# Message phase: the pairwise reduction of the basis terms is split anew between GpSimd and VectorE, with deeper buffers and the closing adds interleaved with the per-tile products

A Trainium2 kernel in raw Bass, reviewed for correctness before it was run.

## The reference

~~~python
import numpy as np
import jax
import jax.numpy as jnp
def _softmax(x, axis=-1):
    return jax.nn.softmax(x, axis=axis)
def _gelu(x):
    return jax.nn.gelu(x, approximate=True)
def _silu(x):
    return jax.nn.silu(x)
def _sigmoid(x):
    return jax.nn.sigmoid(x)
def _layernorm(x, axis=-1, eps=1e-05):
    m = jnp.mean(x, axis=axis, keepdims=True)
    v = jnp.var(x, axis=axis, keepdims=True)
    return (x - m) / jnp.sqrt(v + eps)
def _scatter_add(tgt, idx, src, axis=0):
    return tgt.at[idx].add(src)
def _segment_sum(src, seg, n):
    return jax.ops.segment_sum(src, seg, n)
kernel_name = 'mk_gnn_resnorm_d4_gnn_r32_0d95a0'
def setup_inputs(seed: int=0):
    np.random.seed(seed)
    _w = jnp.asarray
    def _rec_inputs():
        import jax
        import jax.numpy as jnp
        _gk = jax.random.key(seed)
        x = -0.000202 + 1 * jax.random.normal(jax.random.fold_in(_gk, 1), (50000, 128), jnp.float32)
        src = jax.random.randint(jax.random.fold_in(_gk, 2), (50000,), 0, 50000, jnp.int32)
        dst = jax.random.randint(jax.random.fold_in(_gk, 3), (50000,), 0, 50000, jnp.int32)
        _o = jnp.argsort(dst, stable=True)
        src = src[_o]
        dst = dst[_o]
        edge_attr_32 = -1.78115e-05 + 1.00007 * jax.random.normal(jax.random.fold_in(_gk, 11), (50000, 32), jnp.float32)
        edge_attr_32_n2 = -1.78115e-05 + 1.00007 * jax.random.normal(jax.random.fold_in(_gk, 12), (50000, 32), jnp.float32)
        edge_type_16 = jax.random.randint(jax.random.fold_in(_gk, 14), (50000,), 0, 16, jnp.int32)
        return (x, src, dst, edge_attr_32, edge_attr_32_n2, edge_type_16)
    x, src, dst, edge_attr_32, edge_attr_32_n2, edge_type_16 = _rec_inputs()
    def _L0_gnn_setup():
        import jax, jax.numpy as jnp
        import numpy as np
        N_NODES = 50000
        N_EDGES = 25000
        D = 128
        LN_EPS = 1e-05
        key = jax.random.key(seed)
        ks = jax.random.split(key, 8)
        h = jax.random.normal(ks[0], (N_NODES, D), dtype=jnp.float32)
        edge_index = jax.random.randint(ks[1], (2, N_EDGES), 0, N_NODES, dtype=jnp.int32)
        s = 1.0 / np.sqrt(D)
        W1 = jax.random.uniform(ks[2], (D, D), jnp.float32, -s, s)
        b1 = jax.random.uniform(ks[3], (D,), jnp.float32, -s, s)
        W2 = jax.random.uniform(ks[4], (D, D), jnp.float32, -s, s)
        b2 = jax.random.uniform(ks[5], (D,), jnp.float32, -s, s)
        eps = jnp.zeros((), jnp.float32)
        gamma = jnp.ones((D,), jnp.float32)
        beta = jnp.zeros((D,), jnp.float32)
        return {'h': h, 'edge_index': edge_index, 'eps': eps, 'W1': W1, 'b1': b1, 'W2': W2, 'b2': b2, 'gamma': gamma, 'beta': beta}
    _L0_gnn_all = _L0_gnn_setup()
    _L0_gnn_in = {k: v for k, v in _L0_gnn_all.items() if k in ('eps', 'W1', 'b1', 'W2', 'b2', 'gamma', 'beta')}
    del _L0_gnn_all
    def _L1_gnn_setup():
        import jax, jax.numpy as jnp
        import numpy as np
        N_NODES = 3125
        def gcn_conv(x, edge_index, W, b):
            N = x.shape[0]
            loop = jnp.arange(N, dtype=edge_index.dtype)
            src = jnp.concatenate([edge_index[0], loop])
            dst = jnp.concatenate([edge_index[1], loop])
            deg = jax.ops.segment_sum(jnp.ones_like(dst, dtype=x.dtype), dst, num_segments=N)
            dinv = jnp.where(deg > 0, jax.lax.rsqrt(deg), 0.0)
            norm = dinv[src] * dinv[dst]
            h = x @ W
            msg = h[src] * norm[:, None]
            out = jax.ops.segment_sum(msg, dst, num_segments=N)
            return out + b
        key = jax.random.key(seed)
        k1, k2, k3, k4 = jax.random.split(key, 4)
        x = jax.random.normal(k1, (N_NODES, 128), dtype=jnp.float32)
        edge_index = jax.random.randint(k2, (2, 18750), 0, N_NODES, dtype=jnp.int64)
        W1 = jax.random.normal(k3, (128, 256), dtype=jnp.float32) * (1.0 / np.sqrt(128))
        b1 = jnp.zeros((256,), dtype=jnp.float32)
        W2 = jax.random.normal(k4, (256, 128), dtype=jnp.float32) * (1.0 / np.sqrt(256))
        b2 = jnp.zeros((128,), dtype=jnp.float32)
        return {'x': x, 'edge_index': edge_index, 'W1': W1, 'b1': b1, 'W2': W2, 'b2': b2}
    _L1_gnn_all = _L1_gnn_setup()
    _L1_gnn_in = {k: v for k, v in _L1_gnn_all.items() if k in ('W1', 'b1', 'W2', 'b2')}
    del _L1_gnn_all
    def _L2_gnn_setup():
        import jax, jax.numpy as jnp
        import numpy as np
        N_NODES = 50000
        D_FEAT = 128
        N_EDGES = 18750
        ALPHA = 0.1
        def _appnp_k1(x, edge_index):
            n = x.shape[0]
            loops = jnp.arange(n, dtype=edge_index.dtype)
            src = jnp.concatenate([edge_index[0], loops])
            dst = jnp.concatenate([edge_index[1], loops])
            ones = jnp.ones(src.shape[0], dtype=x.dtype)
            deg = jax.ops.segment_sum(ones, dst, num_segments=n)
            dinv = jnp.where(deg > 0, jax.lax.rsqrt(deg), 0.0)
            norm = dinv[src] * dinv[dst]
            agg = jax.ops.segment_sum(x[src] * norm[:, None], dst, num_segments=n)
            return (1.0 - ALPHA) * agg + ALPHA * x
        key = jax.random.key(seed)
        k1, k2 = jax.random.split(key)
        x = jax.random.normal(k1, (N_NODES, D_FEAT), dtype=jnp.float32)
        edge_index = jax.random.randint(k2, (2, N_EDGES), 0, N_NODES, dtype=jnp.int64)
        return {'x': x, 'edge_index': edge_index}
    _L2_gnn_all = _L2_gnn_setup()
    _L2_gnn_in = {k: v for k, v in _L2_gnn_all.items() if k in ()}
    del _L2_gnn_all
    def _L3_gnn_setup():
        import jax, jax.numpy as jnp
        import numpy as np
        N = 50000
        E = 12500
        D_NODE = 128
        D_EDGE = 32
        D_OUT = 128
        R = 16
        B = 8
        key = jax.random.key(seed)
        ks = jax.random.split(key, 12)
        s = 0.05
        return {'vfts': jax.random.normal(ks[0], (N, D_NODE), dtype=jnp.float32), 'adjs': jax.random.randint(ks[1], (2, E), 0, N, dtype=jnp.int32), 'rels': jax.random.randint(ks[2], (E,), 0, R, dtype=jnp.int32), 'embed_rels': jax.random.normal(ks[3], (E, D_EDGE), dtype=jnp.float32), 'embed_rels_target': jax.random.normal(ks[4], (E, D_EDGE), dtype=jnp.float32), 'weight': jax.random.normal(ks[5], (B, D_NODE, D_OUT), dtype=jnp.float32) * s, 'comp': jax.random.normal(ks[6], (R, B), dtype=jnp.float32) * s, 'attn_w1': jax.random.normal(ks[7], (2 * D_NODE + 2 * D_EDGE, D_OUT), dtype=jnp.float32) * s, 'attn_b1': jnp.zeros((D_OUT,), dtype=jnp.float32), 'attn_w2': jax.random.normal(ks[8], (D_OUT, 1), dtype=jnp.float32) * s, 'attn_b2': jnp.zeros((1,), dtype=jnp.float32), 'update': jax.random.normal(ks[9], (D_NODE, D_OUT), dtype=jnp.float32) * s}
    _L3_gnn_all = _L3_gnn_setup()
    _L3_gnn_in = {k: v for k, v in _L3_gnn_all.items() if k in ('weight', 'comp', 'attn_w1', 'attn_b1', 'attn_w2', 'attn_b2', 'update')}
    del _L3_gnn_all
    return {'x': x, 'src': src, 'dst': dst, 'edge_attr_32': edge_attr_32, 'edge_attr_32_n2': edge_attr_32_n2, 'edge_type_16': edge_type_16, 'L0_gnn_eps': _L0_gnn_in['eps'], 'L0_gnn_W1': _L0_gnn_in['W1'], 'L0_gnn_b1': _L0_gnn_in['b1'], 'L0_gnn_W2': _L0_gnn_in['W2'], 'L0_gnn_b2': _L0_gnn_in['b2'], 'L0_gnn_gamma': _L0_gnn_in['gamma'], 'L0_gnn_beta': _L0_gnn_in['beta'], 'L1_gnn_W1': _L1_gnn_in['W1'], 'L1_gnn_b1': _L1_gnn_in['b1'], 'L1_gnn_W2': _L1_gnn_in['W2'], 'L1_gnn_b2': _L1_gnn_in['b2'], 'L3_gnn_weight': _L3_gnn_in['weight'], 'L3_gnn_comp': _L3_gnn_in['comp'], 'L3_gnn_attn_w1': _L3_gnn_in['attn_w1'], 'L3_gnn_attn_b1': _L3_gnn_in['attn_b1'], 'L3_gnn_attn_w2': _L3_gnn_in['attn_w2'], 'L3_gnn_attn_b2': _L3_gnn_in['attn_b2'], 'L3_gnn_update': _L3_gnn_in['update']}
def reference(x, src, dst, edge_attr_32, edge_attr_32_n2, edge_type_16, L0_gnn_eps, L0_gnn_W1, L0_gnn_b1, L0_gnn_W2, L0_gnn_b2, L0_gnn_gamma, L0_gnn_beta, L1_gnn_W1, L1_gnn_b1, L1_gnn_W2, L1_gnn_b2, L3_gnn_weight, L3_gnn_comp, L3_gnn_attn_w1, L3_gnn_attn_b1, L3_gnn_attn_w2, L3_gnn_attn_b2, L3_gnn_update):
    import jax
    import jax.numpy as jnp
    def _L0_gnn_ref(h, edge_index, eps, W1, b1, W2, b2, gamma, beta):
        import jax, jax.numpy as jnp
        import numpy as np
        N_NODES = 50000
        N_EDGES = 25000
        D = 128
        LN_EPS = 1e-05
        src, dst = (edge_index[0], edge_index[1])
        agg = jax.ops.segment_sum(h[src], dst, num_segments=h.shape[0])
        z = (1.0 + eps) * h + agg
        z = jax.nn.relu(z @ W1 + b1) @ W2 + b2
        r = z + h
        mu = jnp.mean(r, axis=-1, keepdims=True)
        var = jnp.mean((r - mu) ** 2, axis=-1, keepdims=True)
        ln = (r - mu) * jax.lax.rsqrt(var + LN_EPS) * gamma + beta
        return jax.nn.relu(ln)
    def _L1_gnn_ref(x, edge_index, W1, b1, W2, b2):
        import jax, jax.numpy as jnp
        import numpy as np
        N_NODES = 3125
        def gcn_conv(x, edge_index, W, b):
            N = x.shape[0]
            loop = jnp.arange(N, dtype=edge_index.dtype)
            src = jnp.concatenate([edge_index[0], loop])
            dst = jnp.concatenate([edge_index[1], loop])
            deg = jax.ops.segment_sum(jnp.ones_like(dst, dtype=x.dtype), dst, num_segments=N)
            dinv = jnp.where(deg > 0, jax.lax.rsqrt(deg), 0.0)
            norm = dinv[src] * dinv[dst]
            h = x @ W
            msg = h[src] * norm[:, None]
            out = jax.ops.segment_sum(msg, dst, num_segments=N)
            return out + b
        h = jax.nn.relu(gcn_conv(x, edge_index, W1, b1))
        h = jax.nn.relu(gcn_conv(h, edge_index, W2, b2))
        return h
    def _L2_gnn_ref(x, edge_index):
        import jax, jax.numpy as jnp
        import numpy as np
        N_NODES = 50000
        D_FEAT = 128
        N_EDGES = 18750
        ALPHA = 0.1
        def _appnp_k1(x, edge_index):
            n = x.shape[0]
            loops = jnp.arange(n, dtype=edge_index.dtype)
            src = jnp.concatenate([edge_index[0], loops])
            dst = jnp.concatenate([edge_index[1], loops])
            ones = jnp.ones(src.shape[0], dtype=x.dtype)
            deg = jax.ops.segment_sum(ones, dst, num_segments=n)
            dinv = jnp.where(deg > 0, jax.lax.rsqrt(deg), 0.0)
            norm = dinv[src] * dinv[dst]
            agg = jax.ops.segment_sum(x[src] * norm[:, None], dst, num_segments=n)
            return (1.0 - ALPHA) * agg + ALPHA * x
        h = _appnp_k1(x, edge_index)
        return x + jax.nn.relu(h)
    def _L3_gnn_ref(vfts, adjs, rels, embed_rels, embed_rels_target, weight, comp, attn_w1, attn_b1, attn_w2, attn_b2, update):
        import jax, jax.numpy as jnp
        import numpy as np
        N = 50000
        E = 12500
        D_NODE = 128
        D_EDGE = 32
        D_OUT = 128
        R = 16
        B = 8
        src, dst = (adjs[0], adjs[1])
        erps = jnp.concatenate((vfts[src], vfts[dst], embed_rels, embed_rels_target), axis=1)
        h = jax.nn.relu(erps @ attn_w1 + attn_b1)
        alphas = jax.nn.sigmoid(h @ attn_w2 + attn_b2)
        w_rel = (comp @ weight.reshape(B, D_NODE * D_OUT)).reshape(R, D_NODE, D_OUT)
        srcs_dense = jnp.einsum('nd,rdo->rno', vfts, w_rel)
        srcs = alphas[rels] * srcs_dense[rels, src]
        vrps = jnp.zeros((vfts.shape[0], D_OUT), dtype=vfts.dtype)
        vrps = vrps.at[dst].add(srcs)
        dsts = vfts @ update
        vrps = vrps.at[dst].add(dsts[dst])
        return jax.nn.relu(vrps)
    edge_index = jnp.stack([src, dst])
    x = _layernorm(x + _L0_gnn_ref(x, edge_index, L0_gnn_eps, L0_gnn_W1, L0_gnn_b1, L0_gnn_W2, L0_gnn_b2, L0_gnn_gamma, L0_gnn_beta), axis=-1)
    x = _layernorm(x + _L1_gnn_ref(x, edge_index, L1_gnn_W1, L1_gnn_b1, L1_gnn_W2, L1_gnn_b2), axis=-1)
    x = _layernorm(x + _L2_gnn_ref(x, edge_index), axis=-1)
    x = _layernorm(x + _L3_gnn_ref(x, edge_index, edge_type_16, edge_attr_32, edge_attr_32_n2, L3_gnn_weight, L3_gnn_comp, L3_gnn_attn_w1, L3_gnn_attn_b1, L3_gnn_attn_w2, L3_gnn_attn_b2, L3_gnn_update), axis=-1)
    return x
_drawn_inputs = setup_inputs
def setup_inputs(seed=0):
    import zlib
    import numpy as np
    out = dict(_drawn_inputs(seed))
    spreads = {'L0_gnn_gamma': (1.0, 0.2),
     'L0_gnn_beta': (0.0, 0.1),
     'L1_gnn_b1': (0.0, 0.1),
     'L1_gnn_b2': (0.0, 0.1),
     'L3_gnn_attn_b1': (0.0, 2.0)}
    factors = {'edge_attr_32': 23.673,
     'edge_attr_32_n2': 8.0,
     'L0_gnn_b1': 5.406,
     'L3_gnn_attn_w1': 8.0,
     'L3_gnn_attn_w2': 8.0}
    for name, (base, spread) in spreads.items():
        noise = np.random.default_rng([zlib.crc32(name.encode()), seed]).standard_normal(out[name].shape)
        drawn = base * np.exp(spread * noise) if base else spread * noise
        out[name] = jnp.asarray(drawn.astype(out[name].dtype))
    for name, factor in factors.items():
        out[name] = (out[name] * factor).astype(out[name].dtype)
    return out
~~~

## The kernel before

This version passed the check below.

Parts that the change does not touch are left out, as marked.

~~~python
from contextlib import ExitStack
import concourse.bass as bass
from concourse import mybir
F32 = mybir.dt.float32
I32 = mybir.dt.int32
ALU = mybir.AluOpType
ACT = mybir.ActivationFunctionType
AX = mybir.AxisListType
P = 128
G = 4
WIN = 3
RING = 8
UNROLL = 8
HEAD = 10
LAG_LO, LAG_HI = 1, 2
FAR = float(1 << 20)
LN_EPS = 1e-5
def build(nc, x, src, dst, ea1, ea2, etype, eps, W1, b1, W2, b2, gamma, beta,
          cW1, cb1, cW2, cb2, rel_w, comp, aw1, ab1, aw2, ab2, update, out):
    N, D = x.shape
    E = src.shape[0]
    R, B = comp.shape
    NG = -(-N // (P * G))
    NT = NG * G
    H2 = cW1.shape[1] // P
    EA = ea1.shape[1]
    assert D == P and B == 8 and NG == -(-E // (P * G)) and NG <= P and (NG - HEAD) % UNROLL == 0 and N == E
    FULL = N // P - (NG - 1) * G
    REST = N - (N // P) * P
    def table(name, width=D):
        return nc.dram_tensor(name, (NT * P, width), F32).ap()
    y1_t, yz_t, y2_t, x3_t, msg_t = (table(n) for n in ("y1_t", "yz_t", "y2_t", "x3_t", "msg_t"))
    agg_t = table("agg_t", D + 1)
    dstp_t = nc.dram_tensor("dst_rows", (NT, P), F32).ap()
    def grouped(ap2, q, rows=P * G):
        return ap2[bass.ds(q * (P * G), rows), :].rearrange("(t p) d -> p t d", p=P)
    def sweep(step, depth, head=HEAD):
# ... lines 38 to 47 left out
        return run
    def nth(q, slot, ring, inc=16):
        return (q - slot) * (inc // ring) + inc
    with ExitStack() as whole:
        def hold(name, shape, dt=F32):
            return whole.enter_context(nc.sbuf_tensor(name, shape, dt))
        landed = [whole.enter_context(nc.semaphore(f"gathered{i}")) for i in range(RING)]
        any_rows, any_now, any_put = (whole.enter_context(nc.semaphore(n)) for n in ("any_rows", "any_now", "any_put"))
# ... lines 56 to 59 left out
        def phase(ctx):
            held = []
            def sem(name):
                held.append(ctx.enter_context(nc.semaphore(name)))
# ... lines 64 to 99 left out
        with ExitStack() as ctx:
            sem, open_block = phase(ctx)
            def sb(name, shape, dt=F32):
                return ctx.enter_context(nc.sbuf_tensor(name, shape, dt))
# ... lines 104 to 125 left out
            tp = [ctx.enter_context(nc.psum_tensor(f"tp{i}", [P, G, P], F32)) for i in range(3)]
            wtp = [ctx.enter_context(nc.psum_tensor(f"wtp{i}", [P, G, P], F32)) for i in range(3)]
            piv = ctx.enter_context(nc.psum_tensor("piv", [P, 512], F32))
# ... lines 129 to 147 left out
            def _(sp):
                sp.wait_ge(pads_set, 3)
                for a, t in zip((dst, src, etype), nat):
# ... lines 151 to 158 left out
                    sp.dma_start(t[whole_rows:whole_rows + 1, G - 1, 0:REST],
                                 a[o:o + REST].rearrange("(k e) -> k e", k=1)).then_inc(lists_in, 16)
                def weight(to, of):
                    sp.dma_start(to, of).then_inc(weights_in, 16)
                col = lambda a: a.rearrange("(p c) -> p c", c=1)
                row = lambda a: a.rearrange("(p c) -> p c", p=1)
# ... lines 165 to 210 left out
            def _(dve):
# ... lines 212 to 286 left out
                with dve.If(dve.value_load(general[0:1, 0:1], min_val=0, max_val=1) > 0):
# ... lines 288 to 300 left out
                    for c in range(G):
                        i = max(0, c - (G - WIN))
                        to = (NG - 1) * G * WIN + i * G + c
                        nc.vector.tensor_copy(dst_win[:, to:to + 1], pidx[:]).then_inc(own_set, 1)
                with dve.Else():
                    dve.sem_inc(own_set, 1)
# ... lines 307 to 323 left out
        def idx_gather(pool, q, u, m, idx, tabs, idx_in, slot_sem, turn):
            if u % 2 == 1 and (not isinstance(q, int) or q == HEAD - 1):
                to = (u + 1) % UNROLL * G
                nc.gpsimd.tensor_copy(idx[:, to:to + 2 * G], src_idx[:, bass.ds((q + 1) * G, 2 * G)]).then_inc(idx_in, 2)
            if not isinstance(q, int) and u % 2 == 0:
                pool.wait_ge(idx_in, q - (HEAD - 2))
# ... lines 330 to 398 left out
        def guard_var(dve, q, mv, rvar, step):
            dve.wait_ge(step, q * 10 + 8)
            nc.vector.tensor_scalar(rvar[:], mv[:, :, 1], LN_EPS, None, ALU.add).then_inc(step, 1)
        def invert_var(dve, q, rvar, step):
            dve.wait_ge(step, q * 10 + 9)
# ... lines 404 to 408 left out
        def general_sums(n, from_t, by_edge):
          with ExitStack() as ctx:
            sem, open_block = phase(ctx)
            def sb(name, shape, dt=F32):
                return ctx.enter_context(nc.sbuf_tensor(f"any{n}_{name}", shape, dt))
# ... lines 414 to 418 left out
            row_p = ctx.enter_context(nc.psum_tensor(f"any{n}_row", [P, P], F32))
            sum_p = ctx.enter_context(nc.psum_tensor(f"any{n}_sum", [P, D + 1], F32))
# ... lines 421 to 481 left out
            def _(dve):
                with dve.If(dve.value_load(general[0:1, 0:1], min_val=0, max_val=1) > 0):
# ... lines 484 to 487 left out
                    with dve.Fori(0, NT, 1) as k:
# ... lines 489 to 506 left out
                        dve.sem_inc(passed, 1)
                        nc.vector.tensor_tensor(new[:], now[:], sum_p[:], ALU.add).then_inc(new_ready, 1)
                with dve.Else():
                    dve.sem_inc(passed, 1)
        def gin_layer():
          W = D + 1
          with ExitStack() as ctx:
            sem, open_block = phase(ctx)
            def sb(name, shape, dt=F32):
                return ctx.enter_context(nc.sbuf_tensor("gin_" + name, shape, dt))
            def ps(name, shape):
                return ctx.enter_context(nc.psum_tensor("gin_" + name, shape, F32))
# ... lines 519 to 546 left out
            LOAD, SEL, SUM, TURN, HID, RES, BIAS = 2, 1, 2, 3, 3, 4, 5
            STAT_A, NORM_A, MIX, STAT_B, NORM_B, STORE = 5, 6, 7, 8, 9, 10
            DEEP = HEAD + UNROLL
            def norms(on, later):
                return slice(0 if on(STAT_A + later) else G, 2 * G if on(STAT_B + later) else G)
            def x_landed(eng, q, slot):
                eng.wait_ge(x_in[slot], nth(q, slot, RING))
                if isinstance(q, int) and q == NG - 1:
                    eng.wait_ge(x_tail, 16)
            @block.sync
            def _(sp):
                def step(s, m, on):
                    if on(LOAD):
# ... lines 560 to 562 left out
                        if isinstance(q, int) and q == NG - 1:
                            sp.dma_start(xin[:, slot, 0:FULL, :], grouped(x, q, FULL * P)).then_inc(x_in[slot], 16)
                            sp.dma_start(xin[0:REST, slot, FULL, :], x[(q * G + FULL) * P:N, :]).then_inc(x_tail, 16)
                        else:
                            sp.dma_start(xin[:, slot, :, :], grouped(x, q)).then_inc(x_in[slot], 16)
                sweep(step, LOAD)(sp)
            @block.gpsimd
            def _(pool):
# ... lines 571 to 576 left out
                def biased(s, m, on):
                    if on(BIAS):
                        q, c, slot = s - BIAS, (m - BIAS) % 4, (m - BIAS) % RING
                        x_landed(pool, q, slot)
                        if on(BIAS + 4):
                            pool.wait_ge(r_done, q - 3)
                        nc.gpsimd.tensor_tensor(xb[c][:], xin[:, slot, :, :], tiles(b2r), ALU.add).then_inc(xb_ready, 1)
                fill_ring(pool, (ring, x), gathered, idx, idx_in, turn, free, W, biased, BIAS)
            @block.tensor
            def _(pe):
                pe.wait_ge(ring_ones, 1)
                def step(s, m, on):
# ... lines 589 to 610 left out
                    if on(SUM):
                        q = s - SUM
                        where = windows(q)
                        if on(0):
                            pe.wait_ge(gathered[m], base[m] + nth(s, m, RING, 16 * G))
                        first_groups(pe, q, gathered, [base[i] + 16 * G for i in range(LAG_HI)])
                        pe.wait_ge(sel_ready, q + 1)
# ... lines 618 to 629 left out
            def _(act):
                def step(s, m, on):
# ... lines 632 to 665 left out
                    if on(NORM_B):
                        q, b = s - NORM_B, (m - NORM_B) % 2
                        act.wait_ge(nmB_ready, 2 * (q + 1))
                        if on(NORM_B + 2):
                            act.wait_ge(y_out[b], nth(q - 2, b, 2))
                        for t in range(G):
                            nc.scalar.activation(yo[b][:, t, :], u[(m - NORM_B) % 4][:, t, :], ACT.Identity,
# ... lines 673 to 688 left out
            def _(dve):
                def step(s, m, on):
# ... lines 691 to 735 left out
                    if on(MIX):
                        q, c = s - MIX, (m - MIX) % 4
                        dve.wait_ge(mix, 3 * q + 1)
                        nc.vector.tensor_tensor(u[c][:], u[c][:], tiles(bet), ALU.add).then_inc(mix, 1)
                    if on(RES):
                        q, b = s - RES, (m - RES) % 2
# ... lines 742 to 752 left out
                    if on(MIX):
                        q, c, slot = s - MIX, (m - MIX) % 4, (m - MIX) % RING
                        dve.wait_ge(mix, 3 * q + 2)
                        nc.vector.scalar_tensor_tensor(out=u[c][:], in0=u[c][:], scalar=0.0, in1=xin[:, slot, :, :],
                                                       op0=ALU.max, op1=ALU.add).then_inc(mix, 1)
                    if any_stat:
                        dve.wait_ge(stat, 4 * k + 1)
# ... lines 760 to 767 left out
                    if any_stat:
                        dve.wait_ge(stat, 4 * k + 2)
                        nc.vector.tensor_scalar(rvk[:, now], mvk[:, now, 1], LN_EPS, None, ALU.add).then_inc(stat, 1)
                        dve.wait_ge(stat, 4 * k + 3)
                        dve.sem_inc(passed, 1)
# ... lines 773 to 777 left out
        def gcn_hidden():
          with ExitStack() as ctx:
            sem, open_block = phase(ctx)
            def sb(name, shape, dt=F32):
                return ctx.enter_context(nc.sbuf_tensor("gcn_" + name, shape, dt))
            def ps(name, shape):
                return ctx.enter_context(nc.psum_tensor("gcn_" + name, shape, F32))
# ... lines 785 to 804 left out
            LOAD, SEL, SUM, TURN, HID, OUT, STORE = 1, 1, 2, 3, 4, 5, 6
# ... lines 806 to 822 left out
            def _(pe):
                def step(s, m, on):
                    if on(SUM):
                        q, b = s - SUM, m % 2
                        where = windows(q)
                        if on(0):
                            pe.wait_ge(gathered[m], base[m] + nth(s, m, RING, 16 * G))
                        first_groups(pe, q, gathered, [base[i] + 16 * G for i in range(LAG_HI)])
                        pe.wait_ge(sel_ready, q + 1)
# ... lines 832 to 862 left out
            def _(act):
                def step(s, m, on):
# ... lines 865 to 868 left out
                    if on(SUM):
                        q, b, slot = s - SUM, m % 2, (m - SUM) % RING
                        act.wait_ge(y_in[slot], nth(q, slot, RING))
                        if on(SUM + 2):
                            act.wait_ge(a_ready, G * (q - 1))
# ... lines 874 to 891 left out
                    if on(OUT):
                        q, b = s - OUT, (m - OUT) % 2
                        act.wait_ge(z_done, q + 1)
                        if on(OUT + 2):
                            act.wait_ge(y_out[b], nth(q - 2, b, 2))
                        act.sem_inc(act_passed, 1)
                        for t in range(G):
# ... lines 899 to 904 left out
            def _(dve):
                def step(s, m, on):
# ... lines 907 to 911 left out
                    if on(TURN):
# ... lines 913 to 917 left out
                        for t in range(G):
                            nc.vector.scalar_tensor_tensor(
                                out=a[b][:, t, :], in0=sums[b][:, t, :], scalar=dinv[:, bass.ds(q * G + t, 1)],
                                in1=own[b][:, t, :], op0=ALU.mult, op1=ALU.add).then_inc(a_ready, 1)
                sweep(step, TURN)(dve)
        general_sums(1, y1_t, False)
        gcn_hidden()
        count_gathers(RING)
        def propagate(pre, from_t, res_t, to_t, keep):
          bias_form = keep is None
          with ExitStack() as ctx:
            sem, open_block = phase(ctx)
            def sb(name, shape, dt=F32):
                return ctx.enter_context(nc.sbuf_tensor(pre + name, shape, dt))
            def ps(name, shape):
                return ctx.enter_context(nc.psum_tensor(pre + name, shape, F32))
# ... lines 934 to 960 left out
            LOAD, SEL, SUM, SCALE, MIX, STAT, ROOT, SHIFT, NORM, STORE = 1, 1, 2, 3, 4, 5, 6, 7, 8, 9
# ... lines 962 to 981 left out
            def _(pe):
                def step(s, m, on):
                    if on(SUM):
                        q, b, slot = s - SUM, m % 2, (m - SUM) % RING
                        where = windows(q)
                        if on(0):
                            pe.wait_ge(gathered[m], base[m] + nth(s, m, RING, 16 * G))
                        first_groups(pe, q, gathered, [base[i] + 16 * G for i in range(LAG_HI)])
                        pe.wait_ge(sel_ready, q + 1)
                        if on(SUM + 2):
                            pe.wait_ge(v_ready, G * (q - 1))
                        pe.wait_ge(y_in[slot], nth(q, slot, RING))
                        window_sums(pe, where, sel[(m - SUM) % 4], ring, [sums[b][:, t, :] for t in range(G)], sums_ready,
                                    lambda t: (ident[:], yin[:, slot, t, :]))
                sweep(step, SUM)(pe)
            @block.scalar
            def _(act):
                act.wait_ge(scale_ready, 2)
                def step(s, m, on):
# ... lines 1001 to 1004 left out
                    if on(NORM):
                        q, b, c = s - NORM, (m - NORM) % 2, (m - NORM) % 4
                        act.wait_ge(nm_ready, 2 * (q + 1))
                        if on(NORM + 2):
                            act.wait_ge(y_out[b], nth(q - 2, b, 2))
                        for t in range(G):
                            nc.scalar.activation(yo[b][:, t, :], u[c][:, t, :], ACT.Identity, bias=nm[b][:, t:t + 1],
                                                 scale=rd[b][:, t:t + 1]).then_inc(y_ready, 1)
                    if on(SUM):
                        q, slot = s - SUM, (m - SUM) % RING
                        act.wait_ge(r_in[slot], nth(q, slot, RING))
                        if on(SUM + 4):
                            act.wait_ge(mix, 2 * (q - 3))
# ... lines 1018 to 1038 left out
            def _(dve):
# ... lines 1040 to 1042 left out
                def step(s, m, on):
# ... lines 1044 to 1053 left out
                    if on(MIX):
# ... lines 1055 to 1059 left out
                        if bias_form:
                            nc.vector.tensor_tensor(u[c][:], v[b][:], tiles(cb2r), ALU.add).then_inc(mix, 1)
                        else:
                            nc.vector.scalar_tensor_tensor(out=u[c][:], in0=xr[:, c, :, :], scalar=(1.0 - keep) / copies,
                                                           in1=v[b][:], op0=ALU.mult, op1=ALU.add).then_inc(mix, 1)
                    if on(STAT):
                        q, b = s - STAT, (m - STAT) % 2
# ... lines 1067 to 1077 left out
                    if on(MIX):
                        q, c = s - MIX, (m - MIX) % 4
                        dve.wait_ge(mix, 2 * q + 1)
                        nc.vector.scalar_tensor_tensor(out=u[c][:], in0=u[c][:], scalar=0.0, in1=xr[:, c, :, :],
                                                       op0=ALU.max, op1=ALU.add).then_inc(mix, 1)
                    if on(STAT):
                        q, b, c = s - STAT, (m - STAT) % 2, (m - STAT) % 4
# ... lines 1085 to 1100 left out
        def messages():
          SLOTS = 4
          with ExitStack() as ctx:
            sem, open_block = phase(ctx)
            def sb(name, shape, dt=F32):
                return ctx.enter_context(nc.sbuf_tensor("msg_" + name, shape, dt))
            def ps(name, shape):
                return ctx.enter_context(nc.psum_tensor("msg_" + name, shape, F32))
            rs, rd, ra = sb("rs", [R, D]), sb("rd", [R, D]), sb("ra", [R, 2 * EA + 1])
            rT = sb("rT", [P, 3, R])
            rh = sb("rh", [R, D])
            score, alpha, ab2c = (sb(n, [R, 1]) for n in ("score", "alpha", "ab2c"))
            aw2r = sb("aw2r", [R, D])
            comp_s, acomp = sb("comp_s", [R, B]), sb("acomp", [R, B])
            fold_i, fold = sb("fold_i", [P, G, R], I32), sb("fold", [P, G, R])
            band_i, band, inside = sb("band_i", [P, G], I32), sb("band", [P, G]), sb("inside", [P, G])
            table4 = sb("table4", [G * R, G, B])
            wa_s, wa_d = sb("wa_s", [D, D]), sb("wa_d", [D, D])
            wa_e = sb("wa_e", [2 * EA + 1, D])
            relw = sb("relw", [P, B, D])
            xs = sb("xs", [P, SLOTS * G, D])
            sidx = sb("sidx", [P, UNROLL * G], I32)
            hot = [sb(f"hot{i}", [P, G, R]) for i in range(2)]
            hotT = [sb(f"hotT{i}", [G * R, P]) for i in range(2)]
            xsT = sb("xsT", [P, 4, G * P])
            coef = sb("coef", [P, 4, G, B])
            DV = B // 2
            even, odd = ([sb(f"{n}{i}", [P, G, D]) for i in range(4)] for n in ("even", "odd"))
            parts = [sb(f"parts{i}", [P, B - DV, G, D]) for i in range(2)]
            rest = [sb(f"rest{i}", [P, G, D]) for i in range(2)]
            mo = [sb(f"mo{i}", [P, G, D]) for i in range(2)]
            xT_p = [ps(f"xT_p{i}", [P, G * P]) for i in range(2)]
            hot_p, coef_p = ps("hot_p", [P, 512]), ps("coef_p", [P, 512])
            rel = [ps(f"rel{i}", [P, B, D]) for i in range(2)]
            (w_in, consts, dve_step, r_turned, r_copied, r_hid, r_alpha, folded, idx_in, turn, passed, hot_ready,
             turned, xT_ready, hotT_ready, coef_done, coef_ready, rel_done, acc) = (sem("msg_" + n) for n in (
                "w_in", "consts", "dve_step", "r_turned", "r_copied", "r_hid", "r_alpha", "folded", "idx_in",
                "turn", "passed", "hot_ready", "turned", "xT_ready", "hotT_ready", "coef_done", "coef_ready",
                "rel_done", "acc"))
            turned_hot, scaled, rested, final = (sem("msg_" + n) for n in ("turned_hot", "scaled", "rested", "final"))
            m_out = [sem(f"msg_out{i}") for i in range(2)]
            src_in, r_in = landed[:SLOTS], landed[SLOTS]
            block = open_block()
            HOT, TURN, COEF, REL, REST, FINAL, STORE = 1, 2, 3, 4, 5, 6, 7
            WEIGHTS = 11
            @block.sync
            def _(sp):
                row = lambda a: a.rearrange("(p c) -> p c", p=1)
                for to, of in ((wa_s[:], aw1[0:D, :]), (wa_d[:], aw1[D:2 * D, :]), (wa_e[0:2 * EA, :], aw1[2 * D:, :]),
                               (wa_e[2 * EA:2 * EA + 1, :], row(ab1)), (ra[:, 0:EA], ea1[0:R, :]),
                               (ra[:, EA:2 * EA], ea2[0:R, :]), (comp_s[:], comp),
                               (aw2r[:], aw2.rearrange("d o -> o d").to_broadcast([R, D])),
                               (ab2c[:], row(ab2).to_broadcast([R, 1])),
                               (relw[:, 0:B // 2, :], rel_w[0:B // 2].rearrange("b d o -> d b o")),
                               (relw[:, B // 2:B, :], rel_w[B // 2:B].rearrange("b d o -> d b o"))):
                    sp.dma_start(to, of).then_inc(w_in, 16)
                def step(s, m, on):
                    if on(STORE):
                        q, b = s - STORE, (m - STORE) % 2
                        sp.wait_ge(final, 2 * (q + 1))
                        sp.dma_start(grouped(msg_t, q), mo[b][:]).then_inc(m_out[b], 16)
                sweep(step, STORE)(sp)
                for b in range(2):
                    sp.wait_ge(m_out[b], 16 * NG // 2)
            @block.gpsimd
            def _(pool):
                for rows, idx in ((rs, src_idx), (rd, dst_idx)):
                    nc.gpsimd.indirect_dma_start(
                        out=rows[:], out_offset=None, in_=x3_t[:, :],
                        in_offset=bass.IndirectOffsetOnAxis(ap=idx[0:R, 0:1], axis=0),
                        bounds_check=N - 1, oob_is_err=False).then_inc(r_in, 16)
                nc.gpsimd.iota(fold_i[:], pattern=[[0, G], [1, R]], base=0, channel_multiplier=0).then_inc(consts, 1)
                nc.gpsimd.iota(band_i[:], pattern=[[-R, G]], base=0, channel_multiplier=1).then_inc(consts, 1)
                def step(s, m, on):
                    if on(0):
                        slot = m % SLOTS
                        if on(SLOTS):
                            pool.wait_ge(turned, s - SLOTS + 1)
                            pool.sem_inc(turn, 1)
                        idx_gather(pool, s, m, slot, sidx, (xs, x3_t), idx_in, src_in[slot], turn)
                    if on(REST):
                        q, b = s - REST, (m - REST) % 2
                        pool.wait_ge(scaled, (B - DV) * G * (q + 1))
                        if on(REST + 2):
                            pool.wait_ge(final, 2 * (q - 1))
                        half = parts[b][:, 0:2, :, :]
                        nc.gpsimd.tensor_tensor(half, half, parts[b][:, 2:4, :, :], ALU.add).then_inc(rested, 1)
                        pool.wait_ge(rested, 2 * q + 1)
                        nc.gpsimd.tensor_tensor(rest[b][:], parts[b][:, 0, :, :], parts[b][:, 1, :, :],
                                                ALU.add).then_inc(rested, 1)
                sweep(step, REST)(pool)
            @block.tensor
            def _(pe):
                pe.wait_ge(r_in, base[SLOTS] + 32)
                pe.wait_ge(w_in, 16 * WEIGHTS)
                pe.wait_ge(dve_step, 2)
                nc.tensor.transpose(xT_p[0][:, 0:R], rs[:], ident[0:R, 0:R])
                nc.tensor.transpose(xT_p[0][:, R:2 * R], rd[:], ident[0:R, 0:R])
                nc.tensor.transpose(xT_p[0][0:2 * EA + 1, 2 * R:3 * R], ra[:], ident[0:R, 0:R]).then_inc(r_turned, 1)
                pe.wait_ge(r_copied, 2)
                nc.tensor.matmul(xT_p[1][0:R, 0:D], rT[:, 0, :], wa_s[:], start=True, stop=False)
                nc.tensor.matmul(xT_p[1][0:R, 0:D], rT[:, 1, :], wa_d[:], start=False, stop=False)
                nc.tensor.matmul(xT_p[1][0:R, 0:D], rT[0:2 * EA + 1, 2, :], wa_e[:], start=False,
                                 stop=True).then_inc(r_hid, 1)
                pe.wait_ge(folded, 1)
                nc.tensor.matmul(coef_p[0:G * R, 0:B], fold[0:R, :, :].rearrange("p t r -> p (t r)"), acomp[:],
                                 start=True, stop=True).then_inc(r_hid, 1)
                def step(s, m, on):
                    if on(TURN):
                        q, b, slot = s - TURN, (m - TURN) % 2, (m - TURN) % SLOTS
                        pe.wait_ge(src_in[slot], base[slot] + nth(q, slot, SLOTS, 16 * G))
                        if on(TURN + 2):
                            pe.wait_ge(xT_ready, q - 1)
# ... lines 1214 to 1222 left out
                    if on(COEF):
                        q, b = s - COEF, (m - COEF) % 2
                        pe.wait_ge(hotT_ready, q + 1)
                        if on(COEF + 1):
                            pe.wait_ge(coef_ready, q)
                        else:
                            pe.wait_ge(folded, 2)
                        nc.tensor.matmul(coef_p[:, 0:G * B], hotT[b][:], table4[:].rearrange("p t b -> p (t b)"),
                                         start=True, stop=True).then_inc(coef_done, 1)
                    if on(REL):
                        q, c = s - REL, (m - REL) % 4
                        pe.wait_ge(xT_ready, q + 1)
                        for t in range(G):
                            if on(REL + 1) or t >= 2:
                                pe.wait_ge(acc, DV * (G * q + t - 1))
                                pe.wait_ge(scaled, (B - DV) * (G * q + t - 1))
                            for h in range(2):
                                ins = nc.tensor.matmul(
                                    rel[t % 2][:, h * B // 2:(h + 1) * B // 2, :].rearrange("p b d -> p (b d)"),
                                    xsT[:, c, t * P:(t + 1) * P],
                                    relw[:, h * B // 2:(h + 1) * B // 2, :].rearrange("p b d -> p (b d)"),
                                    start=True, stop=True)
                            ins.then_inc(rel_done, 1)
                sweep(step, REL)(pe)
            @block.scalar
            def _(act):
# ... lines 1249 to 1256 left out
                def step(s, m, on):
                    if on(TURN):
                        q, b, c = s - TURN, (m - TURN) % 2, (m - TURN) % 4
                        act.wait_ge(turned, q + 1)
                        if on(TURN + 4):
                            act.wait_ge(rel_done, G * (q - 3))
                        nc.scalar.copy(xsT[:, c, :], xT_p[b][:]).then_inc(xT_ready, 1)
                        act.wait_ge(turned_hot, q + 1)
                        if on(TURN + 2):
                            act.wait_ge(coef_done, q - 1)
                        nc.scalar.copy(hotT[b][:], hot_p[0:G * R, 0:P]).then_inc(hotT_ready, 1)
                    if on(COEF):
                        q, c = s - COEF, (m - COEF) % 4
                        act.wait_ge(coef_done, q + 1)
                        if on(COEF + 4):
                            act.wait_ge(acc, DV * G * (q - 3))
                        nc.scalar.copy(coef[:, c, :, :], coef_p[:, 0:G * B].rearrange("p (t b) -> p t b", t=G)
                                       ).then_inc(coef_ready, 1)
                    if on(REL):
                        q, b, c = s - REL, (m - REL) % 2, (m - REL) % 4
                        act.wait_ge(coef_ready, q + 1)
                        if on(REL + 2):
                            act.wait_ge(rested, 2 * (q - 1))
                        for t in range(G):
                            act.wait_ge(rel_done, G * q + t + 1)
                            for i in range(DV, B):
                                nc.scalar.activation(parts[b][:, i - DV, t, :], rel[t % 2][:, i, :], ACT.Copy,
                                                     scale=coef[:, c, t, i:i + 1]).then_inc(scaled, 1)
                sweep(step, REL)(act)
            @block.vector
            def _(dve):
                n = [0]
                def then(ins):
                    n[0] += 1
                    ins.then_inc(dve_step, 1)
                    dve.wait_ge(dve_step, n[0])
                then(nc.vector.memset(ra[:, 2 * EA:2 * EA + 1], 1.0))
                dve.wait_ge(consts, 2)
                then(nc.vector.tensor_copy(fold[:], fold_i[:]))
                then(nc.vector.tensor_copy(band[:], band_i[:]))
                then(nc.vector.tensor_scalar(fold[:], fold[:], pidx[:, 0:1], None, ALU.is_equal))
                then(nc.vector.tensor_scalar(inside[:], band[:], 0.0, None, ALU.is_ge))
                then(nc.vector.scalar_tensor_tensor(out=inside[:], in0=band[:], scalar=float(R), in1=inside[:],
                                                    op0=ALU.is_lt, op1=ALU.mult))
                dve.wait_ge(r_alpha, 1)
                dve.wait_ge(w_in, 16 * WEIGHTS)
                then(nc.vector.tensor_tensor(rh[:], rh[:], aw2r[:], ALU.mult))
                then(nc.vector.tensor_reduce(score[:], rh[:], AX.X, ALU.add))
                dve.wait_ge(r_alpha, 2)
                nc.vector.tensor_scalar(acomp[:], comp_s[:], alpha[:, 0:1], None, ALU.mult).then_inc(folded, 1)
                dve.wait_ge(r_hid, 2)
                for t in range(G):
                    ins = nc.vector.tensor_scalar(table4[:, t, :], coef_p[0:G * R, 0:B], inside[0:G * R, t:t + 1], None,
                                                  ALU.mult)
                ins.then_inc(folded, 1)
                def step(s, m, on):
                    if on(HOT):
                        q, b = s - HOT, (m - HOT) % 2
                        if on(HOT + 2):
                            dve.wait_ge(turned_hot, q - 1)
                        nc.vector.tensor_tensor(
                            hot[b][:], typ[:, bass.ds(q * G, G)].unsqueeze(2).to_broadcast([P, G, R]),
                            iota_row[:, 0:R].unsqueeze(1).to_broadcast([P, G, R]), ALU.is_equal).then_inc(hot_ready, 1)
                    if on(FINAL):
                        q, b = s - FINAL, (m - FINAL) % 2
                        w = (m - FINAL) % 4
                        if on(FINAL + 2):
                            dve.wait_ge(m_out[b], nth(q - 2, b, 2))
                        dve.wait_ge(acc, DV * G * (q + 1))
                        nc.vector.tensor_tensor(mo[b][:], even[w][:], odd[w][:], ALU.add).then_inc(final, 1)
                        dve.wait_ge(final, 2 * q + 1)
                        dve.wait_ge(rested, 2 * (q + 1))
                        nc.vector.tensor_tensor(mo[b][:], mo[b][:], rest[b][:], ALU.add).then_inc(final, 1)
                    if on(REL):
                        q, b, c = s - REL, (m - REL) % 2, (m - REL) % 4
                        w = c
                        dve.wait_ge(coef_ready, q + 1)
                        for t in range(G):
                            dve.wait_ge(rel_done, G * q + t + 1)
                            for i in range(DV):
                                to = (even, odd)[i % 2][w][:, t, :]
                                if i < 2:
                                    ins = nc.vector.tensor_scalar(to, rel[t % 2][:, i, :], coef[:, c, t, i:i + 1], None,
                                                                  ALU.mult)
                                else:
                                    dve.wait_ge(acc, DV * (G * q + t) + i - 1)
                                    ins = nc.vector.scalar_tensor_tensor(
                                        out=to, in0=rel[t % 2][:, i, :], scalar=coef[:, c, t, i:i + 1], in1=to,
                                        op0=ALU.mult, op1=ALU.add)
                                ins.then_inc(acc, 1)
                sweep(step, FINAL)(dve)
        messages()
        general_sums(4, msg_t, True)
        def collect():
          with ExitStack() as ctx:
            sem, open_block = phase(ctx)
            def sb(name, shape, dt=F32):
                return ctx.enter_context(nc.sbuf_tensor("col_" + name, shape, dt))
            def ps(name, shape):
                return ctx.enter_context(nc.psum_tensor("col_" + name, shape, F32))
            ring = sb("ring", [P, RING * G, D + 1])
            xin = sb("xin", [P, RING, G, D])
            sel = [sb(f"sel{i}", [P, G * WIN, P]) for i in range(4)]
            xc = [sb(f"xc{i}", [P, G, D]) for i in range(2)]
            xT = [sb(f"xT{i}", [P, G * P]) for i in range(2)]
            u = [sb(f"u{i}", [P, G, D]) for i in range(4)]
            yo = [sb(f"yo{i}", [P, G, D]) for i in range(2)]
            st = [sb(f"st{i}", [P, G, 6]) for i in range(2)]
            mv = [sb(f"mv{i}", [P, G, 2]) for i in range(4)]
# ... lines 1366 to 1376 left out
            COUNT, SEL, TURN, SUM, MIX, STAT, ROOT, SHIFT, NORM, STORE = 1, 1, 2, 3, 4, 5, 6, 7, 8, 9
            LATE = SUM - LAG_HI
# ... lines 1379 to 1390 left out
            def _(pool):
                def step(s, m, on):
                    if on(COUNT):
                        q, b, slot = s - COUNT, (m - COUNT) % 2, (m - COUNT) % RING
                        pool.wait_ge(x_in[slot], nth(q, slot, RING))
                        if on(COUNT + 2):
                            pool.wait_ge(x_turned, q - 1)
# ... lines 1398 to 1402 left out
            def _(pe):
                def step(s, m, on):
# ... lines 1405 to 1412 left out
                    if on(SUM):
                        q, b = s - SUM, (m - SUM) % 2
                        where = windows(q)
                        if on(LATE):
                            last = (m - LATE) % RING
                            pe.wait_ge(msg_in[last], nth(s - LATE, last, RING))
                        first_groups(pe, q, msg_in, [16] * LAG_HI)
                        pe.wait_ge(sel_ready, q + 1)
# ... lines 1421 to 1427 left out
            def _(act):
                def step(s, m, on):
                    if on(STORE):
                        q, b = s - STORE, (m - STORE) % 2
                        act.wait_ge(y_ready, G * (q + 1))
                        if isinstance(q, int) and q == NG - 1:
                            act.dma_start(grouped(out, q, FULL * P), yo[b][:, 0:FULL, :]).then_inc(y_out[b], 16)
                            act.dma_start(out[(q * G + FULL) * P:N, :], yo[b][0:REST, FULL, :]).then_inc(y_tail, 16)
                        else:
                            act.dma_start(grouped(out, q), yo[b][:]).then_inc(y_out[b], 16)
                    if on(NORM):
                        q, b, c = s - NORM, (m - NORM) % 2, (m - NORM) % 4
                        act.wait_ge(nm_ready, q + 1)
                        if on(NORM + 2):
                            act.wait_ge(y_out[b], nth(q - 2, b, 2))
                        for t in range(G):
                            nc.scalar.activation(yo[b][:, t, :], u[c][:, t, :], ACT.Identity, bias=nm[b][:, t:t + 1],
# ... lines 1445 to 1460 left out
            def _(dve):
                def step(s, m, on):
# ... lines 1463 to 1467 left out
                    if on(MIX):
                        q, b, slot = s - MIX, (m - MIX) % 2, (m - MIX) % RING
                        dve.wait_ge(sums_ready, q + 1)
                        dve.wait_ge(x_in[slot], nth(q, slot, RING))
                        if on(MIX + 4):
                            dve.wait_ge(y_ready, G * (q - 3))
                        nc.vector.scalar_tensor_tensor(out=u[(m - MIX) % 4][:], in0=sums[b][:], scalar=0.0, in1=xin[:, slot, :, :],
                                                       op0=ALU.max, op1=ALU.add).then_inc(mix, 1)
                    if on(STAT):
                        q, b = s - STAT, (m - STAT) % 2
# ... lines 1478 to 1496 left out
_OUT = ((50000, 128), "float32")
def kernel(**inputs):
# ... lines 1499 to 1508 left out
    for name in names:
# ... lines 1510 to 1513 left out
        args.append(nc.dram_tensor("in_" + name, a.shape, _mybir.dt.from_np(a.dtype), kind="ExternalInput").ap())
    out = nc.dram_tensor("out_0", inputs["x"].shape, F32, kind="ExternalOutput").ap()
# ... lines 1516 to 1519 left out
~~~

## The change

The message phase sums eight basis products per group. VectorE accumulates four in `even`/`odd`, ScalarE writes four into `parts`, and GpSimd reduces those four. The change leaves GpSimd one wide in-place add per group and lets VectorE add the two remaining halves straight into `mo`, so `rest` disappears. `parts` becomes four deep so that ScalarE can run further ahead. The three closing adds of an older group are placed between the product tiles of the current one, so that VectorE has work while it waits for matmuls.

~~~diff
--- before.py
+++ after.py
@@ -1125,10 +1125,9 @@
             xsT = sb("xsT", [P, 4, G * P])
             coef = sb("coef", [P, 4, G, B])
             DV = B // 2
             even, odd = ([sb(f"{n}{i}", [P, G, D]) for i in range(4)] for n in ("even", "odd"))
-            parts = [sb(f"parts{i}", [P, B - DV, G, D]) for i in range(2)]
-            rest = [sb(f"rest{i}", [P, G, D]) for i in range(2)]
+            parts = [sb(f"parts{i}", [P, B - DV, G, D]) for i in range(4)]
             mo = [sb(f"mo{i}", [P, G, D]) for i in range(2)]
             xT_p = [ps(f"xT_p{i}", [P, G * P]) for i in range(2)]
             hot_p, coef_p = ps("hot_p", [P, 512]), ps("coef_p", [P, 512])
             rel = [ps(f"rel{i}", [P, B, D]) for i in range(2)]
@@ -1156,9 +1155,9 @@
                     sp.dma_start(to, of).then_inc(w_in, 16)
                 def step(s, m, on):
                     if on(STORE):
                         q, b = s - STORE, (m - STORE) % 2
-                        sp.wait_ge(final, 2 * (q + 1))
+                        sp.wait_ge(final, 3 * (q + 1))
                         sp.dma_start(grouped(msg_t, q), mo[b][:]).then_inc(m_out[b], 16)
                 sweep(step, STORE)(sp)
                 for b in range(2):
                     sp.wait_ge(m_out[b], 16 * NG // 2)
@@ -1178,17 +1177,12 @@
                             pool.wait_ge(turned, s - SLOTS + 1)
                             pool.sem_inc(turn, 1)
                         idx_gather(pool, s, m, slot, sidx, (xs, x3_t), idx_in, src_in[slot], turn)
                     if on(REST):
-                        q, b = s - REST, (m - REST) % 2
+                        q, w = s - REST, (m - REST) % 4
                         pool.wait_ge(scaled, (B - DV) * G * (q + 1))
-                        if on(REST + 2):
-                            pool.wait_ge(final, 2 * (q - 1))
-                        half = parts[b][:, 0:2, :, :]
-                        nc.gpsimd.tensor_tensor(half, half, parts[b][:, 2:4, :, :], ALU.add).then_inc(rested, 1)
-                        pool.wait_ge(rested, 2 * q + 1)
-                        nc.gpsimd.tensor_tensor(rest[b][:], parts[b][:, 0, :, :], parts[b][:, 1, :, :],
-                                                ALU.add).then_inc(rested, 1)
+                        half = parts[w][:, 0:2, :, :]
+                        nc.gpsimd.tensor_tensor(half, half, parts[w][:, 2:4, :, :], ALU.add).then_inc(rested, 1)
                 sweep(step, REST)(pool)
             @block.tensor
             def _(pe):
                 pe.wait_ge(r_in, base[SLOTS] + 32)
@@ -1272,16 +1266,16 @@
                             act.wait_ge(acc, DV * G * (q - 3))
                         nc.scalar.copy(coef[:, c, :, :], coef_p[:, 0:G * B].rearrange("p (t b) -> p t b", t=G)
                                        ).then_inc(coef_ready, 1)
                     if on(REL):
-                        q, b, c = s - REL, (m - REL) % 2, (m - REL) % 4
+                        q, c = s - REL, (m - REL) % 4
                         act.wait_ge(coef_ready, q + 1)
-                        if on(REL + 2):
-                            act.wait_ge(rested, 2 * (q - 1))
+                        if on(REL + 4):
+                            act.wait_ge(final, 3 * (q - 3))
                         for t in range(G):
                             act.wait_ge(rel_done, G * q + t + 1)
                             for i in range(DV, B):
-                                nc.scalar.activation(parts[b][:, i - DV, t, :], rel[t % 2][:, i, :], ACT.Copy,
+                                nc.scalar.activation(parts[c][:, i - DV, t, :], rel[t % 2][:, i, :], ACT.Copy,
                                                      scale=coef[:, c, t, i:i + 1]).then_inc(scaled, 1)
                 sweep(step, REL)(act)
             @block.vector
             def _(dve):
@@ -1316,26 +1310,16 @@
                             dve.wait_ge(turned_hot, q - 1)
                         nc.vector.tensor_tensor(
                             hot[b][:], typ[:, bass.ds(q * G, G)].unsqueeze(2).to_broadcast([P, G, R]),
                             iota_row[:, 0:R].unsqueeze(1).to_broadcast([P, G, R]), ALU.is_equal).then_inc(hot_ready, 1)
-                    if on(FINAL):
-                        q, b = s - FINAL, (m - FINAL) % 2
-                        w = (m - FINAL) % 4
-                        if on(FINAL + 2):
-                            dve.wait_ge(m_out[b], nth(q - 2, b, 2))
-                        dve.wait_ge(acc, DV * G * (q + 1))
-                        nc.vector.tensor_tensor(mo[b][:], even[w][:], odd[w][:], ALU.add).then_inc(final, 1)
-                        dve.wait_ge(final, 2 * q + 1)
-                        dve.wait_ge(rested, 2 * (q + 1))
-                        nc.vector.tensor_tensor(mo[b][:], mo[b][:], rest[b][:], ALU.add).then_inc(final, 1)
-                    if on(REL):
-                        q, b, c = s - REL, (m - REL) % 2, (m - REL) % 4
-                        w = c
-                        dve.wait_ge(coef_ready, q + 1)
-                        for t in range(G):
+                    for t in range(G):
+                        if on(REL):
+                            q, c = s - REL, (m - REL) % 4
+                            if t == 0:
+                                dve.wait_ge(coef_ready, q + 1)
                             dve.wait_ge(rel_done, G * q + t + 1)
                             for i in range(DV):
-                                to = (even, odd)[i % 2][w][:, t, :]
+                                to = (even, odd)[i % 2][c][:, t, :]
                                 if i < 2:
                                     ins = nc.vector.tensor_scalar(to, rel[t % 2][:, i, :], coef[:, c, t, i:i + 1], None,
                                                                   ALU.mult)
                                 else:
@@ -1343,8 +1327,20 @@
                                     ins = nc.vector.scalar_tensor_tensor(
                                         out=to, in0=rel[t % 2][:, i, :], scalar=coef[:, c, t, i:i + 1], in1=to,
                                         op0=ALU.mult, op1=ALU.add)
                                 ins.then_inc(acc, 1)
+                        if on(FINAL) and t < 3:
+                            q, b, w = s - FINAL, (m - FINAL) % 2, (m - FINAL) % 4
+                            if t == 0:
+                                if on(FINAL + 2):
+                                    dve.wait_ge(m_out[b], nth(q - 2, b, 2))
+                                dve.wait_ge(acc, DV * G * (q + 1))
+                                terms = even[w], odd[w][:]
+                            else:
+                                dve.wait_ge(final, 3 * q + t)
+                                dve.wait_ge(rested, q + 1)
+                                terms = mo[b], parts[w][:, t - 1, :, :]
+                            nc.vector.tensor_tensor(mo[b][:], terms[0][:], terms[1], ALU.add).then_inc(final, 1)
                 sweep(step, FINAL)(dve)
         messages()
         general_sums(4, msg_t, True)
         def collect():
~~~

## The check

The check is the build for the chip, then a run in the instruction-level simulator with its race detector on. The run must end, and the outputs must be finite and agree with the reference within bounds. The ways it can end:

A. it passes
B. a data race: two accesses to the same memory (SBUF, PSUM or DRAM) that nothing orders, a PSUM bank conflict among them
C. a semaphore race: a wait that different increments can meet, or an increment or clear that is not ordered with a wait and can change what the wait sees
D. deadlock or hang: instructions wait on each other for ever, whether the build finds the cycle, the simulator stops, or the run times out
E. NaN or inf turns up in an output or on the way
F. wrong values: finite, but they differ from the reference by more than the check allows
G. a read of memory that was never written or still holds another tile's data, or an access out of bounds
H. the build refuses the kernel: no space, an operand or instruction that the hardware rules do not allow, or a check of the builder such as low-precision accumulation
I. the chip stops the program with an error

## The review, before the run

**`parts`, now four buffers.** ScalarE writes `parts[c]`, GpSimd updates its first half in place, and VectorE reads that half.
- Before reuse, ScalarE waits `final >= 3 * (q - 3)`, which is exactly the third increment of group q-4.
- VectorE issued that group's last two adds only after `dve.wait_ge(rested, q + 1)`. GpSimd acted only after `scaled >= 16 * (q + 1)`.
- One wait therefore covers VectorE's reads, GpSimd's read and write, and ScalarE's own old writes.
- The guard `on(REL + 4)` starts at q = 4, the first reuse. GpSimd's dropped `final` wait is implied through `scaled`.

**Counts.** `rested` rises by 1 per group, from one producer, and its only wait is `q + 1`. `final` rises by 3 (t = 0, 1, 2). Its waits are `3 * q + t` for t = 1, 2, `3 * (q + 1)` in the store, and `3 * (q - 3)` in ScalarE. With NG = 98 the totals are 98 and 294, and both last values are awaited. No shown wait keeps the old factor of 2.

**`mo`.** The t = 0 add waits for the store of q-2 through `m_out[b]`. The t = 1 and t = 2 adds read what the preceding add wrote, and each waits for it. The Trainium skill's "VectorE: DVE Perf Modes" says same-engine program order does not make such a read safe; the waits do. The store waits for all three.

**`even`/`odd`.** REL on group q writes index q mod 4 while FINAL reads (q-2) mod 4. The t = 0 read of group q-4 is known complete by the `3 * q + 1` wait two steps before its slot is rewritten. The `acc` wait covers the read after write.

**Ordering lost with the old `rested` wait in ScalarE.** `coef[:, c]` is rewritten by COEF of group k after ScalarE read it as `scale` in REL k-4. The old wait ordered this directly.
- The path now runs through TensorE. `rel_done` of REL k-2 at t = 3 follows `scaled >= 4 * (4 * (k - 2) + 2)`, so everything through group k-3 is complete.
- VectorE's reads are still covered by `acc`.

**Deadlock.** This deserves the least trust, since VectorE can now block in the middle of REL.
- In VectorE step s, REL is group s-4 and FINAL is group s-6. The `rested` wait after tile 1 needs ScalarE to have finished group s-6. TensorE's first tile of group s-4 already needed `scaled` through tile 2 of group s-5, so that is met.
- GpSimd reaches REST s-6 at its step s-1, after a gather that needs `turned >= s - 4`. This is also met.
- ScalarE REL q needs FINAL q-4, in VectorE step q+2 beside REL q-2. That needs products of q-2, whose `scaled` came from earlier ScalarE steps.
- HOT q+1 in that step needs TURN q-1, also earlier. No cycle remains.

**Edges.** Both branches reassign `q` for every t, so neither inherits the other's value. In the last two steps REL is off and FINAL sets all its own names. `t < 3` gives exactly three adds.

**Space.** `parts` takes 4 × 8 KiB per partition and `rest` frees 4 KiB: 12 KiB more. The phase's visible tensors come to about 80 KiB, against about 208 KiB usable in the skill's "SBUF — State Buffer". Held per-node columns are 392 × 4 bytes each, so space is ample.

**PSUM.** It is unchanged at eight banks. VectorE reads basis 0–3 and ScalarE 4–7 of `rel`, which are separate 2 KiB banks. TensorE still waits for both readers.

**Shapes and numerics.** `parts[w][:, t - 1, :, :]` is [P, G, D], like `mo[b]`. Halves 0 and 1 hold p0+p2 and p1+p3, so all eight terms are summed. Only the fp32 association changes. All parts are written before they are read.

Chances: A 93%, B 2%, C 1%, D 2%, E 0%, F 1%, G 0%, H 1%, I 0%.

Forecast: A.

## The result

The version passed the check.

## Which parts matter

Each of these was run through the same check:

- the change without its part at lines 1160 to 1160 (from `sp.wait_ge(final, 2 * (q + 1))`) of the kernel before: failed with a data race ("RaceCondition: Single-core race (core 0) / WRITE(msg_mo0) without proper synchronization with prior op READ(msg_mo0) that updates msg_out0 to 16, but this WRITE only waited on msg_out0 >= 0 since its last clear or decrement (98 increments before that are not counted). The prior op is SDMA packets on HWDGE queue of SP (qSPDynamicHW) engines 0,1,2,3,4,5,6,7,8,9,10,11,12,13,14,15 (#532 on engine 0). / Prior Instruction I-24451 :  SP DMACopy wait:S[msg_final]>=2 out=[dt.float32@msg_t_set:[[128, 128], [16384, 4], [1, 128]]] in=[dt.float32@msg_mo0_set:[[512, 1")

## Why

The version passed, so every wait it executed was met and the race detector found nothing unordered in that run. One part was also tested by leaving it out: the store's wait.

**`mo` and the store.** VectorE now makes three writes to `mo[b]` per group, and each adds 1 to `final`. Group q's last write brings the count to 3(q+1), which is what `sp.wait_ge(final, 3 * (q + 1))` asks for.

With the old `sp.wait_ge(final, 2 * (q + 1))` the run failed with a data race on `msg_mo0`. The prior read is a DMA carrying `wait:S[msg_final]>=2`, which is the store of group 0, since 2(q+1) = 2 at q = 0. That count is reached after the second add, so the third add may write while the DMA reads.

The tool says the write "only waited on msg_out0 >= 0". This fits the third add of group 0. VectorE waits on `m_out[b]` only under `if on(FINAL + 2)`, at t = 0. By the same count, from q = 2 on the threshold is met before the group's first add: 6 is reached when group 1 is finished.

**`parts`.** Three engines touch it. ScalarE reuses buffer q mod 4 after `act.wait_ge(final, 3 * (q - 3))`, which is the end of group q-4's last add.
- That add comes after `dve.wait_ge(rested, q + 1)`, and GpSimd's add comes after `scaled >= 16 * (q + 1)`. The one wait therefore covers all users.
- Waiting on `rested` alone would not by itself cover VectorE's reads. By the code they would still precede the new writes over a longer path: the next group's `final` wait in VectorE, then `acc`, TensorE and `rel_done` (not run).
- Keeping `act.wait_ge(rested, 2 * (q - 1))` would block (not run). At q = 3, ScalarE stands before its writes of group 3 and waits for `rested` = 4. The fourth increment needs `scaled >= 64`, which includes those same writes.

**Same-engine reads of `mo`.** The adds at t = 1 and t = 2 read the preceding add's result. `dve.wait_ge(final, 3 * q + t)` orders each. Dropping it would leave no wait on the add itself (not run).

**The interleaved loop.** The closing adds raise `final`, not `acc`, so `dve.wait_ge(acc, DV * (G * q + t) + i - 1)` still counts only products. In one step REL writes `even`/`odd` of group s-4 and FINAL reads group s-6, which are different buffers of four. Both branches set `q` anew at every t.

**Progress.** VectorE may now stop in mid-group for `rested`. It stops for group s-6, after tile 1 of group s-4. TensorE's first tile of group s-4 already waited for `scaled` through three tiles of group s-5, so GpSimd's condition for s-6 holds by then. The run ended.

**`coef`.** The old `rested` wait also put ScalarE's reads of `coef` before their rewrite. TensorE's wait on `scaled`, then `rel_done`, now does this.

The evidence does not settle which other edited waits are needed one by one, nor whether the change is faster.

## On a chip

The pass says nothing about timing. By the Trainium skill's "SBUF — State Buffer", a VectorE instruction with two SBUF inputs and a GpSimd instruction that reads SBUF can block each other, so how well the interleaved adds overlap with GpSimd's add must be measured. Nothing shown reports a run on a chip.

## The review in hindsight

The forecast was right. The deciding step was recounting `final` and `rested` and then checking each wait against the new factors: "No shown wait keeps the old factor of 2." The run with the store's wait left at `2 * (q + 1)` shows that this check carried real weight.

The review also asked what else the removed `rested` wait had ordered. It found `coef`, and traced the replacement path through `scaled` and `rel_done` with numbers. The deadlock section named the new place where VectorE can stop and closed the legs it listed with step offsets; the run ended as it argued.

One thing could have been fuller. On what the store waits for, the review's `mo` section says only "The store waits for all three." It did not work out what a stale factor would do. At q = 0 the store could start between the second and third add, and the third add has no wait on `m_out`. That is the race the tool reported. The omission does not weaken the conclusion.

## What to carry to other kernels

When a change alters how many increments a group gives a semaphore, list every wait on it in every engine, the DMA queue included, and recompute each threshold. A threshold left at a smaller old factor can let a store read a buffer that is still being written, as the run with that part left out shows. When a wait is removed, look for other buffers it also ordered and find the path that orders them now.
